# A change to a kernel

A Trainium2 kernel in raw Bass. Each change is traced through the code before it is run; then its result is given, and at the end why.

## The inputs

From the reference program:

~~~python
kernel_name = 'mk_conv_attn_hybrid_d2_conv_nhwc512_r4_eaf68a'
~~~

The reference program's inputs, by name, type and shape:

~~~text
x: float32 [16, 16, 16, 128]
L0_conv_w_qkv: float32 [1536, 128]
L0_conv_pos_embedding: float32 [15, 15]
L0_conv_w_out: float32 [128, 512]
L0_conv_b_out: float32 [128]
L1_attn_w_qkv: float32 [128, 384]
L1_attn_b_qkv: float32 [384]
L1_attn_w_out: float32 [128, 128]
L1_attn_b_out: float32 [128]
L1_ffn_router_w: float32 [8, 128]
L1_ffn_router_b: float32 [8]
L1_ffn_fc1_w: float32 [8, 512, 128]
L1_ffn_fc1_b: float32 [8, 512]
L1_ffn_fc2_w: float32 [8, 128, 256]
L1_ffn_fc2_b: float32 [8, 128]
~~~

## The kernel

This version passes the check below. Parts that the changes do not touch are left out, as marked.

~~~python
import numpy as np
import concourse.bass as bass
from concourse import mybir
from contextlib import ExitStack
B, C = 16, 128
TOK = 256
NTOK = B * TOK
H0, D0 = 16, 32
NCH = H0 * D0 // 128
WIN = 64
NWIN = TOK // WIN
H1, D1 = 8, 16
PAD1 = 32
QK1 = 2 * C
W1COLS = 2 * QK1 + H1 * PAD1
E, HID, TOPK = 8, 256, 2
NFC = E * HID // 128
TS = 256
NS = TS // 128
REGION = NTOK
NULL_ROW = E * REGION
NT = (TOPK * NTOK - E) // TS + E
ROW = C + 2
WT = 4 * 128 + 2 * C + 5
STG = 4
XB = 6
YB = 3
GRP = 512
NGRP = NTOK // GRP
MAXT = NTOK // TS
PBUFS = 4
AU, BU = 4, 8
GU = 10
QUAD = 4
PTBUFS = 6
SCALE0 = D0 ** -0.5
SCALE1 = C ** -0.5
EPS = 1e-5
C0_DMAS, C1_DMAS, F_DMAS = (2 + NCH) * 16, 22 * 16, 16
GN_FIRST = B // 4
class Image:
    def __init__(self, j, half, par):
        self.j, self.half, self.par = j, half, par
    def cols(self, width):
        return slice(self.j * width, (self.j + 1) * width)
def wait(eng, sem, value):
    if value <= 0:
        return
    eng.wait_ge(sem, value)
def chunk_use(n):
    return n + n // NCH
def value_use(pr):
    return (NCH + 1) * pr + NCH
def steps_back(J, prev, n, back):
    k = n - back
    if k >= 0:
        return [] if J is None else [(J, k)]
    return [] if prev is None else [(prev, k + BU)]
def four_heads(J, prev, n):
    return [(x, k - QUAD + 1) for x, k in steps_back(J, prev, n, 3)] if n % QUAD == 2 else []
def turned(J, prev, n):
    if n % 2:
        return []
    u = n // 2 - 1
    return [(x, u % AU) for x in ((J if u >= 0 else prev),) if x is not None]
def applied(J, prev, n):
    return turned(J, prev, n - 1) if n % 2 else []
def collected(J, prev, n):
    if n % 2:
        return []
    return applied(J, prev, n - 1) if n else ([] if prev is None else [(prev, 2)])
def values_made(G, A, n):
    if n % NCH:
        return []
    return [(x, (n // NCH - 1) % 2) for x in ((G if n else A),) if x is not None]
def hybrid_kernel(nc, x_tok, x_ch, w0, wo0, bo0, pos, mask, ident_d, gmat_d, sel_d, iota_d,
                  w1, bq1, bk1, bv1, wo1, bo1, rw, rb, f1, f1b, f2, f2b, out):
    f32, f32r, u32 = mybir.dt.float32, mybir.dt.float32r, mybir.dt.uint32
    ALU, ACT, AX = mybir.AluOpType, mybir.ActivationFunctionType, mybir.AxisListType
    ctx = ExitStack()
    with ctx:
        def sb(name, shape, dt=f32):
            return ctx.enter_context(nc.sbuf_tensor(name, shape, dt))
        def sem(name):
            return ctx.enter_context(nc.semaphore(name))
        def sem2(name):
            return [sem(f"{name}{p}") for p in range(2)]
        ident = sb("ident", [128, 128])
        t2f = sb("t2f", [C, TOK])
        gmat = t2f[:, 0:128]
        masks = t2f[:, 128:256].rearrange("p (r x y) -> p r x y", r=2, x=8)
        posr = sb("posr", [128, 8, 8])
        bias0 = sb("bias0", [128, 2, 8, 8])
        half = sb("half", [128, B])
        wo0s = sb("wo0s", [128, NCH, C])
        bo0s = sb("bo0s", [128, 2, C])
        wo1s = sb("wo1s", [128, 2, C])
        bo1s = sb("bo1s", [128, 2, C])
        bq1s = sb("bq1s", [C, 2])
        bq1x = sb("bq1x", [C, 2])
        bk1s = sb("bk1s", [C, 2])
        is_low = sb("is_low", [128, 1])
        bq1l = sb("bq1l", [C, 2])
        bv1s = sb("bv1s", [128, 2])
        rws = sb("rws", [C, E])
        rbs = sb("rbs", [128, 2, E])
# ... lines 107 to 113 left out
        spare = sb("spare", [128, NT, NS])
        ones = sb("ones", [128, 128])
        later = sb("later", [128, 128])
        laterf = sb("laterf", [128, 128], mybir.dt.int32)
        ebase = sb("ebase", [128, E])
# ... lines 119 to 128 left out
        both = sb("both", [128, 2, 2, E])
# ... lines 130 to 138 left out
        with ExitStack() as first:
            def sf(name, shape):
                return first.enter_context(nc.sbuf_tensor(name, shape, f32))
# ... lines 142 to 149 left out
        def sa_(name, shape, dt=f32):
            return attention.enter_context(nc.sbuf_tensor(name, shape, dt))
        w0h = sa_("w0h", [C, 2 * NCH * 128], f32r)
        w0l = sa_("w0l", [C, 2 * NCH * 128], f32r)
        wvh = sa_("wvh", [C, H0 * D0], f32r)
# ... lines 155 to 216 left out
        slots = nc.dram_tensor("slots", (NULL_ROW + TS, ROW), f32).ap()
        ysl = nc.dram_tensor("ysl", (TOPK * NTOK + NT * TS, C), f32).ap()
        def bank(name):
            return ctx.enter_context(nc.psum_tensor(name, [128, 512], f32))
        pG, pM, pSA, pSB, pTA, pTB, pOA, pOB = (bank(n) for n in ("pG", "pM", "pSA", "pSB", "pTA", "pTB", "pOA", "pOB"))
        d_x = [sem(f"d_x{n}") for n in range(4)]
        d_c0 = sem("d_c0")
# ... lines 224 to 228 left out
        z_half, z_kv, z_low = sem("z_half"), sem2("z_kv"), sem("z_low")
        c_w0h, c_w0l, c_wvh, c_wvl, c_w1s, c_w1h, c_w1l, c_bq, c_bias = (
            sem(n) for n in ("c_w0h", "c_w0l", "c_wvh", "c_wvl", "c_w1s", "c_w1h", "c_w1l", "c_bq", "c_bias"))
        gn_st, gn_ag, gn_sq, gn_e2, gn_mm, gn_cp, gn_q, gn_v, gn_eps, gn_pow = (
            sem(n) for n in ("gn_st", "gn_ag", "gn_sq", "gn_e2", "gn_mm", "gn_cp", "gn_q", "gn_v", "gn_eps", "gn_pow"))
        x_c, x_s, x_h, x_l = sem("x_c"), sem("x_s"), sem("x_h"), sem("x_l")
        g_mm, g_ev = sem("g_mm"), sem("g_ev")
        sa_mm, sa_add, sa_max, sa_sub, sa_exp, sa_sum, sa_rcp, sa_nrm = (
            sem(n) for n in ("sa_mm", "sa_add", "sa_max", "sa_sub", "sa_exp", "sa_sum", "sa_rcp", "sa_nrm"))
        ta_mm, ta_ev, oa_mm, oa_ev = (sem(n) for n in ("ta_mm", "ta_ev", "oa_mm", "oa_ev"))
        sb_mm, sb_max, sb_exp, sb_rcp, sb_nrm = (sem(n) for n in ("sb_mm", "sb_max", "sb_exp", "sb_rcp", "sb_nrm"))
        tb_mm, tb_ev, ob_mm, ob_ev = (sem(n) for n in ("tb_mm", "tb_ev", "ob_mm", "ob_ev"))
# ... lines 241 to 271 left out
        LAGS = (2, 1, 0, -1, -2, -3, -4, -5)
        def peeled(i):
            return [Image(i + lag, (i + lag) // 2, (i + lag) % 2) if 0 <= i + lag < B else None for lag in LAGS]
        def pipeline(iteration, after=None):
            for i in range(-2, B + 5):
                iteration(*peeled(i))
                if after is not None:
                    after(i)
        def draining(A, M, Bm):
            if A is None and M is not None and M.j == B - 1:
                return 0
            return 1 if M is None and Bm is not None else None
        def rows_landed(eng):
            for b in range(YB):
                eng.wait_ge(y_dma[b], 16 * NS * ((NT - 1 - b) // YB + 1))
        def projection(J, use):
            return pM if J.j < 2 and use % 2 else pG
        def projection_read(J, use):
            return J.j * GU + use - (1 if J.j < 2 else 0)
        GN_PARTS = (range(0, GN_FIRST), range(GN_FIRST, B))
        block = ctx.enter_context(nc.Block())
        @block.sync
        def _(sp):
# ... lines 295 to 322 left out
            def iteration(X, G, A, M, Bm, R, L, K):
                if A is not None:
                    wait(sp, m_t, A.j - 1)
                if A is not None:
                    sp.dma_start(xt[:, A.par, :, :],
                                 xt_v[:, A.j:A.j + 1, :, :].rearrange("p b s c -> p (b s) c"))\
                      .then_inc(xt_dma[A.par], 16)
                if L is not None:
                    wait(sp, z_slot[L.par], L.half * 16)
                    sp.dma_start(slots_v[:, L.j:L.j + 1, :].rearrange("e b n -> e (b n)"),
                                 zeros_d.partition_broadcast(E)).then_inc(z_slot[L.par], 16)
                if R is not None:
                    sp.wait_ge(r_t, R.j + 1)
                    sp.dma_start(res2[:, R.cols(TOK)], t2[:, :, :].rearrange("p s c -> p (s c)")).then_inc(res_dma, 16)
            def after(i):
                if i == B:
                    sp.wait_ge(sa_mm, B * AU)
                    sp.wait_ge(oa_mm, B * AU)
                    sp.dma_start(fw[:, :, 0:4 * 128], f1.rearrange("p (e k) -> p e k", e=E)).then_inc(d_fw, 16)
                    sp.dma_start(fw[:, :, 4 * 128:4 * 128 + 2 * C], f2.rearrange("p (e k) -> p e k", e=E)).then_inc(d_fw, 16)
                    sp.dma_start(fw[:, :, WT - 5:WT - 1], f1b.rearrange("p (e k) -> p e k", e=E)).then_inc(d_fw, 16)
                    sp.dma_start(fw[:, :, WT - 1], f2b.rearrange("e c -> c e"), allow_slow_non_contiguous=True)\
                      .then_inc(d_fw, 16)
            pipeline(iteration, after)
# ... lines 347 to 367 left out
        def _(pool):
            pool.memset(half[:, :], -0.5).then_inc(z_half, 1)
            pool.wait_ge(z_half, 1)
            pool.memset(v0[:, 0, :, :, :, :, :], 0.0).then_inc(z_kv[0], 1)
            pool.memset(ones[:, :], 1.0).then_inc(z_pool, 1)
            def group_roots(part):
                t = slice(GN_PARTS[part].start, GN_PARTS[part].stop)
                pool.wait_ge(gn_eps, part + 1)
                pool.tensor_tensor(grs[:, t], gsq[:, t], half[:, t], ALU.pow).then_inc(gn_pow, 1)
                pool.wait_ge(gn_pow, part + 1)
            group_roots(0)
            def iteration(X, G, A, M, Bm, R, L, K):
                if X is not None and X.j == GN_FIRST:
                    group_roots(1)
                if X is not None and X.j == 1:
# ... lines 383 to 387 left out
                    pool.iota(ebase[:, :], [[REGION, E]], base=0, channel_multiplier=0,
                              allow_small_or_imprecise_dtypes=True).then_inc(z_pool, 1)
                    pool.iota(step_n[:, :], [[TS, MAXT]], base=0, channel_multiplier=0, allow_small_or_imprecise_dtypes=True)
                    pool.iota(tile_n[:, :], [[1, NT]], base=0, channel_multiplier=0, allow_small_or_imprecise_dtypes=True)
                    pool.iota(row_n[:, :], [[128, NS]], base=0, channel_multiplier=1, allow_small_or_imprecise_dtypes=True)
                    pool.iota(spare[:, :, :], [[TS, NT], [128, NS]], base=TOPK * NTOK, channel_multiplier=1,
                              allow_small_or_imprecise_dtypes=True)
                    pool.iota(upto[:, :, :], [[1, E], [-1, E]], base=0, channel_multiplier=0,
                              allow_small_or_imprecise_dtypes=True).then_inc(z_pool, 1)
                for n in range(8):
                    if n == 0 and M is not None:
# ... lines 399 to 423 left out
                    if n == 6 and K is not None:
# ... lines 425 to 427 left out
                        pool.wait_ge(q_slot, K.j + 1)
                    if n == (7 if Bm is not None else 4) and L is not None:
                        if L.j == 0:
                            pool.wait_ge(z_pool, 4)
# ... lines 432 to 454 left out
                    if X is not None and n == 4:
                        pool.wait_ge(x_h, X.j + 1)
                        pool.tensor_tensor(xnl[:, X.par, :], xns[:, :], xnh[:, X.par, :].bitcast(f32),
                                           ALU.subtract).then_inc(x_l, 1)
                    if n == (7 if Bm is not None else 4) and L is not None:
                        for k in range(2):
                            pool.tensor_copy(rec[:, L.par, :, k, 0:C], tn2[:, L.par, :, :])
# ... lines 462 to 481 left out
        def _(a):
# ... lines 483 to 485 left out
            a.wait_ge(d_w0, 16)
            a.activation(w0h[:, :], w0s, ACT.Copy).then_inc(c_w0h, 1)
            a.wait_ge(d_wv, 16)
            a.activation(wvh[:, :], wvs, ACT.Copy).then_inc(c_wvh, 1)
            def iteration(X, G, A, M, Bm, R, L, K):
                def keys_or_queries(n):
                    a.wait_ge(g_mm, G.j * GU + (chunk_use(n) + 1))
                    if n < NCH:
                        wait(a, sa_mm, (G.j - 1) * AU)
                        a.activation(k0[:, G.par, n, :], projection(G, chunk_use(n))[:, 0:TOK], ACT.Copy).then_inc(g_ev, 1)
                    else:
                        wait(a, sa_mm, (G.j - 1) * AU)
                        if G.j < 2:
                            a.wait_ge((c_wvl, c_w1l)[G.j], 1)
                        a.activation(q0[:, G.par, n - NCH, :], projection(G, chunk_use(n))[:, 0:TOK], ACT.Copy,
                                     scale=SCALE0).then_inc(g_ev, 1)
                for n in range(8):
                    if Bm is not None and n == 0:
# ... lines 504 to 507 left out
                    if R is not None and n == 3:
                        a.wait_ge(ob_mm, R.j * BU + BU)
                        wait(a, r_o, R.j)
                        for g in range(2):
                            last = a.activation(o1[:, g, :], pOB[:, g * TOK:(g + 1) * TOK], ACT.Identity,
                                                bias=bv1s[:, g:g + 1])
                        last.then_inc(ob_ev, 1)
# ... lines 515 to 526 left out
                    for J, pr in values_made(G, A, n):
                        a.wait_ge(g_mm, J.j * GU + (value_use(pr) + 1))
                        if J.j < 2:
                            a.wait_ge(z_kv[J.j], 1)
                        wait(a, oa_mm, (J.j - 1) * AU)
                        for w in range(2):
                            for half_ in range(2):
                                last = a.activation(
                                    v0[WIN * half_:WIN * half_ + WIN, J.par, 2 * pr + w, :, :, half_, :],
                                    projection(J, value_use(pr))[WIN * w:WIN * w + WIN, :]
                                    .rearrange("p (j b r d) -> p j b r d", j=2, b=2, d=D0)[:, :, half_, :, :], ACT.Copy)
                        last.then_inc(g_ev, 1)
                    if M is not None and n == 7:
                        a.wait_ge(m_q, M.j + 1)
# ... lines 541 to 565 left out
                    if Bm is not None:
# ... lines 567 to 570 left out
                        for qc in range(2):
                            last = a.activation(pb[:, b, qc, :], (pSB, pSA)[n % 2][:, qc * TOK:(qc + 1) * TOK], ACT.Exp,
                                                bias=mxb[:, b, qc:qc + 1], accum_out=smb[:, b, qc:qc + 1])
                        last.then_inc(sb_exp, 1)
                    if X is not None and n == 3:
                        wait(a, g_mm, (X.j - 1) * GU)
                        a.wait_ge(x_s, X.j + 1)
                        a.activation(xnh[:, X.par, :], xns[:, :], ACT.Copy).then_inc(x_h, 1)
# ... lines 579 to 585 left out
                    for J, u in turned(A, M, n):
                        wait(a, ta_mm, J.j * AU + (u + 1))
                        wait(a, oa_mm, J.j * AU + (u - 1))
                        a.activation(pta[:, u % 2, :], pTA[:, :], ACT.Copy).then_inc(ta_ev, 1)
            def after(i):
                if i == -1:
# ... lines 592 to 608 left out
            def weights(t):
                if t >= STG:
                    a.wait_ge(y_ev, t - STG + 1)
                e = a.value_load(t_exp[0:1, t:t + 1], min_val=0, max_val=E - 1)
                a.activation(ws[:, t % STG, :], fw[:, bass.ds(e, 1), :].rearrange("p a k -> p (a k)"), ACT.Copy)\
                 .then_inc(e_w, 1)
            def gate(t):
                a.wait_ge(e_w, t + 1)
                a.wait_ge(e_h1, t + 1)
                wait(a, e_gat, t - 1)
                for c in range(2):
                    last = a.activation(sil[:, t % 2, c, :], (pSA, pSB)[t % 2][:, c * TS:(c + 1) * TS], ACT.Silu,
                                        bias=ws[:, t % STG, WT - 5 + c:WT - 4 + c])
                last.then_inc(e_sil, 1)
            def evict(t):
                a.wait_ge(e_y, t + 1)
                wait(a, y_T, t - 1)
                a.activation(yt[:, t % 2, :], (pOB, pOA)[t % 2][:, 0:TS], ACT.Identity,
                             bias=ws[:, t % STG, WT - 1:WT]).then_inc(y_ev, 1)
            weights(0)
# ... lines 629 to 640 left out
        def _(v):
# ... lines 642 to 656 left out
            def group_variance(images, part):
                t = slice(images.start, images.stop)
                v.wait_ge(gn_mm, part)
                v.tensor_copy(gsum[:, t, :], pOB[:, 2 * t.start:2 * t.stop].rearrange("p (b t) -> p b t", t=2))\
                 .then_inc(gn_cp, 1)
                v.wait_ge(gn_cp, part)
                v.tensor_tensor(gsq[:, t], gsum[:, t, 0], gsum[:, t, 0], ALU.mult).then_inc(gn_q, 1)
                v.wait_ge(gn_q, part)
                v.tensor_tensor(gsq[:, t], gsum[:, t, 1], gsq[:, t], ALU.subtract).then_inc(gn_v, 1)
                v.wait_ge(gn_v, part)
                v.tensor_scalar(gsq[:, t], gsq[:, t], EPS, None, ALU.add).then_inc(gn_eps, 1)
            statistics(GN_PARTS[0], 1)
            group_variance(GN_PARTS[0], 1)
            v.wait_ge(c_w0h, 1)
            v.tensor_tensor(w0l[:, :], w0s, w0h[:, :].bitcast(f32), ALU.subtract).then_inc(c_w0l, 1)
            v.wait_ge(c_wvh, 1)
            v.tensor_tensor(wvl[:, :], wvs, wvh[:, :].bitcast(f32), ALU.subtract).then_inc(c_wvl, 1)
# ... lines 674 to 680 left out
            v.wait_ge(z_pool, 3)
            v.tensor_scalar(later[:, :], laterf[:, :], 0.0, None, ALU.is_gt).then_inc(z_later, 1)
            def iteration(X, G, A, M, Bm, R, L, K):
                def reciprocal_b(n):
                    b = n % PBUFS
                    v.wait_ge(sb_exp, Bm.j * BU + (n + 1))
                    wait(v, sb_nrm, Bm.j * BU + (n + 1 - PBUFS))
                    v.reciprocal(rcb[:, b, :], smb[:, b, :]).then_inc(sb_rcp, 1)
                for n in range(8):
# ... lines 690 to 779 left out
                    if Bm is not None:
                        bank, b1 = (pSB, pSA)[n % 2], n % PBUFS
                        v.wait_ge(sb_mm, Bm.j * BU + (n + 1))
                        v.tensor_reduce(mxb[:, b1, :], bank[:, :].rearrange("p (a k) -> p a k", a=2), AX.X, ALU.max,
                                        negate=True).then_inc(sb_max, 1)
                    if M is not None and n == 3:
                        for s in range(2):
# ... lines 787 to 790 left out
                    if A is not None and n % 4 == 0:
                        if A.j == 0 and n == 0:
                            v.wait_ge(c_bias, 1)
                        for u, bank in ((n // 2, pSA), (n // 2 + 1, pTA)):
                            v.wait_ge(sa_mm, A.j * AU + (u + 1))
                            wait(v, ta_mm, (A.j - 1) * AU + (u + 1))
                            v.tensor_tensor(pa[:, u, :, :].rearrange("p (r c) k -> p r c k", r=2),
                                            bank[:, :].rearrange("p (r c k) -> p r c k", r=2, c=NCH),
                                            bias0[:, :, :, :].rearrange("p r x y -> p r (x y)").unsqueeze(2)
                                            .to_broadcast([128, 2, NCH, WIN]), ALU.add).then_inc(sa_add, 1)
                    if M is not None and n == 4:
                        wait(v, m_T, M.j)
# ... lines 803 to 814 left out
                    if A is not None and n % 2 == 0:
                        u = n // 2
                        b = u % 2
                        v.wait_ge(sa_add, A.j * AU + (u + 1))
                        v.tensor_reduce(mxa[:, b, :], pa[:, u, :, :], AX.X, ALU.max).then_inc(sa_max, 1)
                    if Bm is not None and n % 2 == 0:
# ... lines 821 to 854 left out
            def after(i):
                if i == -1:
                    v.wait_ge(c_w1h, 1)
                    v.tensor_tensor(w1l[:, :], w1p[:, :], w1h[:, :].bitcast(f32), ALU.subtract).then_inc(c_w1l, 1)
                    group_variance(GN_PARTS[1], 2)
                    v.wait_ge(d_c0, C0_DMAS)
                    v.tensor_reduce(is_low[:, :], ident[:, :].rearrange("p (r t d) -> p t r d", t=2, d=D1)[:, 1, :, :],
                                    AX.XY, ALU.add).then_inc(z_low, 1)
                    v.wait_ge(z_low, 1)
                    v.wait_ge(c_bq, 1)
                    v.tensor_tensor(bq1l[:, :], bq1x[:, :], is_low[:, :].to_broadcast([C, 2]), ALU.mult).then_inc(z_low, 1)
# ... lines 866 to 901 left out
            v.wait_ge(t_chain, 12)
            v.tensor_scalar(t_row[:, :], first_row[:, :], float(NULL_ROW), None, ALU.min).then_inc(t_drow, 1)
            def use_of_tiles():
                v.tensor_tensor(own[:, :, :], iota[:, :].unsqueeze(1).to_broadcast([128, NT, E]),
                                of_e[:, :].unsqueeze(2).to_broadcast([128, NT, E]), ALU.is_equal).then_inc(t_chain, 1)
                v.wait_ge(t_chain, 13)
                v.tensor_tensor(ownn[:, :, :], own[:, :, :], cnt[:, :].unsqueeze(1).to_broadcast([128, NT, E]),
                                ALU.mult).then_inc(t_chain, 1)
                v.wait_ge(t_chain, 14)
                v.tensor_reduce(left[:, :], ownn[:, :, :], AX.X, ALU.add).then_inc(t_chain, 1)
                v.wait_ge(t_chain, 15)
                v.tensor_tensor(left[:, :], left[:, :], within[:, :], ALU.subtract).then_inc(t_chain, 1)
                v.wait_ge(t_chain, 16)
                v.tensor_tensor(valid[:, :, :], left[:, :].unsqueeze(2).to_broadcast([128, NT, NS]),
                                row_n[:, :].unsqueeze(1).to_broadcast([128, NT, NS]), ALU.is_gt).then_inc(t_chain, 1)
                v.wait_ge(t_chain, 17)
                v.tensor_tensor(unused[:, :, :], valid[:, :, :], spare[:, :, :],
                                ALU.mult).then_inc(t_chain, 1)
                v.wait_ge(t_chain, 18)
                v.tensor_tensor(unused[:, :, :], spare[:, :, :], unused[:, :, :],
                                ALU.subtract).then_inc(t_valid, 1)
            def tokens(t):
                v.wait_ge(e_xT, t + 1)
                wait(v, e_h2, t - 1)
                v.tensor_copy(xs[:, t % 2, :], pG[:, 0:TS]).then_inc(e_x, 1)
            def gated(t):
                v.wait_ge(e_h2, t + 1)
                v.wait_ge(e_sil, t + 1)
                wait(v, e_y, t - 1)
                for c in range(2):
                    last = v.scalar_tensor_tensor(act[:, t % 2, c, :], (pTA, pTB)[t % 2][:, c * TS:(c + 1) * TS],
                                                  ws[:, t % STG, WT - 3 + c:WT - 2 + c], sil[:, t % 2, c, :],
                                                  ALU.add, ALU.mult)
                last.then_inc(e_gat, 1)
            def rows_out(t):
                v.wait_ge(x_dma[t % XB], 16 * (t // XB + 1))
                wait(v, y_dma[t % YB], 16 * NS * (t // YB))
                wait(v, e_dst, 2 * t)
                v.tensor_tensor(dsf[:, :], xt2[:, t % XB, :, C + 1].bitcast(u32), valid[:, t, :], ALU.mult)\
                 .then_inc(e_dst, 1)
                v.wait_ge(e_dst, 2 * t + 1)
                v.tensor_tensor(dst[:, t % YB, :], dsf[:, :], unused[:, t, :], ALU.add).then_inc(e_dst, 1)
            def weighted(t):
                v.wait_ge(y_T, t + 1)
                v.tensor_tensor(yo[:, t % YB, :, :], pM[:, 0:TS].rearrange("p (s c) -> p s c", s=NS),
                                xt2[:, t % XB, :, C:C + 1].to_broadcast([128, NS, C]), ALU.mult).then_inc(y_w, 1)
            v.wait_ge(t_dexp, 1)
            tokens(0)
            use_of_tiles()
            v.wait_ge(t_valid, 1)
            for t in range(NT + 2):
                if t + 1 < NT:
                    tokens(t + 1)
                if 0 <= t - 2:
                    rows_out(t - 2)
                if t < NT:
                    gated(t)
                if 0 <= t - 2:
                    weighted(t - 2)
            for g in range(NGRP):
                if g == 0:
                    v.wait_ge(res_dma, 16 * B)
                v.wait_ge(y_in[g // 2], 64)
                v.tensor_tensor(yc[:, 0, g, :], yc[:, 0, g, :], res2[:, g * GRP:(g + 1) * GRP], ALU.add).then_inc(o_one, 1)
        @block.tensor
        def _(pe):
            def split_product(out_, wh, wl, xh, xl):
                pe.matmul(out_, wh, xh, start=True, stop=False)
                pe.matmul(out_, wl, xh, start=False, stop=False)
                return pe.matmul(out_, wh, xl, start=False, stop=True)
            def group_means(part):
                images = GN_PARTS[part]
                pe.wait_ge(gn_e2, part + 1)
                pe.matmul(pOB[:, 2 * images.start:2 * images.stop], gmat,
                          gmv[:, images.start:images.stop, :].rearrange("p b t -> p (b t)"),
                          start=True, stop=True).then_inc(gn_mm, 1)
            pe.wait_ge(d_gm, 16)
            group_means(0)
            def iteration(X, G, A, M, Bm, R, L, K):
                def keys_or_queries(n):
                    if n == 0:
                        pe.wait_ge(x_l, G.j + 1)
                        if G.j == 0:
                            pe.wait_ge(c_w0l, 1)
                        if G.j == 1:
                            pe.wait_ge(gn_cp, 1)
                            group_means(1)
                    wait(pe, g_ev, projection_read(G, chunk_use(n)))
                    c = NCH + n if n < NCH else n - NCH
                    split_product(projection(G, chunk_use(n))[:, 0:TOK], w0h[:, c * 128:(c + 1) * 128], w0l[:, c * 128:(c + 1) * 128],
                                  xnh[:, G.par, :], xnl[:, G.par, :]).then_inc(g_mm, 1)
                for n in range(8):
                    if Bm is not None:
                        if n == 0:
                            pe.wait_ge(m_qlo, Bm.j + 1)
                        wait(pe, sb_exp, Bm.j * BU + (n - 1))
                        if A is not None and n % 2 == 1:
                            pe.wait_ge(sa_add, A.j * AU + (n // 2 + 1))
                        r, g = PAD1 * (n % 4), n // 4
                        for qc in range(2):
                            for part in range(2):
                                mm = pe.matmul((pSB, pSA)[n % 2][:, qc * TOK:(qc + 1) * TOK],
                                               q1[r:r + PAD1, Bm.par, g, qc * 128:(qc + 1) * 128],
                                               k1[r:r + PAD1, Bm.par, part, g, :],
                                               start=(part == 0), stop=(part == 1))
                        mm.then_inc(sb_mm, 1)
                    if A is not None and n % 4 == 0:
                        u = n // 2
                        if u == 0:
                            pe.wait_ge(g_ev, A.j * GU + (chunk_use(2 * NCH - 1) + 1))
                        wait(pe, sa_add, A.j * AU + u)
                        wait(pe, ta_ev, A.j * AU + u - 1)
                        if Bm is not None:
                            wait(pe, sb_exp, Bm.j * BU + n)
                        for pr in range(2):
                            for c in range(NCH):
                                for r, bank in ((u, pSA), (u + 1, pTA)):
                                    for w in range(2):
                                        t = 128 * pr + WIN * w
                                        mm = pe.matmul(bank[WIN * w:WIN * w + WIN, (pr * NCH + c) * WIN:(pr * NCH + c + 1) * WIN],
                                                       q0[D0 * r:D0 * r + D0, A.par, c, t:t + WIN],
                                                       k0[D0 * r:D0 * r + D0, A.par, c, t:t + WIN], start=True, stop=True)
                                    if pr == 1 and c == NCH - 1:
                                        mm.then_inc(sa_mm, 1)
                    if G is not None and n % 2 == 1:
                        keys_or_queries(n)
                    for J, k in steps_back(Bm, R, n, 2):
                        wait(pe, sb_nrm, J.j * BU + (k + 1))
                        wait(pe, tb_ev, J.j * BU + k)
                        for kc in range(2):
                            for qc in range(2):
                                mm = pe.transpose(pTB[:, kc * TOK + qc * 128:kc * TOK + (qc + 1) * 128],
                                                  pb[:, k % PBUFS, qc, kc * 128:(kc + 1) * 128], ident[:, :])
                        mm.then_inc(tb_mm, 1)
                    if G is not None and n % 2 == 0:
                        keys_or_queries(n)
                    for J, k in four_heads(Bm, R, n):
                        wait(pe, tb_ev, J.j * BU + (k + QUAD))
                        if k == 0:
                            if J.j == 0:
                                pe.wait_ge(gn_cp, 2)
                                pe.wait_ge(d_c0, C0_DMAS)
                            wait(pe, ob_ev, J.j)
                            wait(pe, m_vev, J.j + 1)
                        for kc in range(2):
                            for h in range(k, k + QUAD):
                                r, g = D1 * 2 * (h % 4), h // 4
                                mm = pe.matmul(pOB[r:r + PAD1, g * TOK:(g + 1) * TOK],
                                               v1[:, J.par, kc, h * PAD1:(h + 1) * PAD1], ptb[:, (J.j * BU + h) % PTBUFS, kc, :],
                                               start=(kc == 0), stop=(kc == 1))
                                if kc == 1:
                                    mm.then_inc(ob_mm, 1)
                    if R is not None and n == 4:
                        pe.wait_ge(ob_ev, R.j + 1)
                        if A is not None:
                            pe.wait_ge(oa_ev, A.j * AU + 1)
                        else:
                            pe.wait_ge(oa_ev, B * AU)
                            pe.wait_ge(r_f, R.j)
                        for s in range(2):
                            for g in range(2):
                                mm = pe.matmul(pOA[:, s * C:(s + 1) * C], o1[:, g, s * 128:(s + 1) * 128],
                                               wo1s[:, g, :], start=(g == 0), stop=(g == 1))
                        mm.then_inc(r_o, 1)
                    if M is not None and n in (5, 6):
                        if n == 5:
                            pe.wait_ge(m_lo, M.j + 1)
                            if M.j == 0:
                                pe.wait_ge(c_w1l, 1)
                        else:
                            pe.wait_ge(m_klo, M.j + 1)
                        for g in range(2):
                            c = (QK1 if n == 5 else 0) + g * 128
                            mm = split_product(pM[:, g * TOK:(g + 1) * TOK], w1h[:, c:c + 128], w1l[:, c:c + 128],
                                               t1h[:, :], t1l[:, :])
                        mm.then_inc(m_k if n == 5 else m_q, 1)
                    for J, u in applied(A, M, n):
                        if u == 0:
                            pe.wait_ge(g_ev, J.j * GU + GU)
                        wait(pe, ta_ev, J.j * AU + (u + 1))
                        wait(pe, oa_ev, J.j * AU + u)
                        if R is not None and n == 5:
                            pe.wait_ge(r_t, R.j + 1)
                        if R is not None and n == 7:
                            pe.wait_ge(r_f, R.j + 1)
                        for w in range(NWIN):
                            for jj in range(2):
                                t = (w // 2 * 2 + jj) * 128 + w % 2 * WIN
                                mm = pe.matmul(pOA[WIN * jj:WIN * jj + WIN, w * WIN:(w + 1) * WIN],
                                               v0[:, J.par, w, jj, u, :, :].rearrange("p a d -> p (a d)"),
                                               pta[:, u % 2, t:t + WIN], start=True, stop=True)
                        mm.then_inc(oa_mm, 1)
                    if M is not None and n == 2:
                        pe.wait_ge(oa_ev, M.j * AU + AU)
                        if L is not None:
                            pe.wait_ge(r_lgev, L.j + 1)
                        else:
                            wait(pe, m_vev, M.j)
                        if K is not None:
                            pe.wait_ge(q_place, K.j + 1)
                        for s in range(2):
                            for c in range(NCH):
                                mm = pe.matmul(pM[:, s * C:(s + 1) * C], o0[:, c, s * 128:(s + 1) * 128],
                                               wo0s[:, c, :], start=(c == 0), stop=(c == NCH - 1))
                        mm.then_inc(m_o, 1)
                    for J, u in turned(A, M, n):
                        wait(pe, sa_nrm, J.j * AU + (u + 1))
                        wait(pe, ta_ev, J.j * AU + u)
                        if A is not None and n % 4 == 0:
                            pe.wait_ge(sa_add, A.j * AU + n // 2 + 2)
                        for jj in range(4):
                            mm = pe.transpose(pTA[:, jj * 128:(jj + 1) * 128],
                                              pa[:, u, 2 * jj:2 * jj + 2, :].rearrange("p h k -> p (h k)"),
                                              ident[:, :])
                        mm.then_inc(ta_mm, 1)
                    if M is not None and n == 4:
                        pe.wait_ge(m_tn, M.j + 1)
                        for s in range(2):
                            mm = pe.transpose(pM[:, s * 128:(s + 1) * 128], tn1[:, s, :], ident[:, :])
                        mm.then_inc(m_T, 1)
                    if R is not None and n == 6:
                        pe.wait_ge(r_tn, R.j + 1)
                        if A is not None:
                            pe.wait_ge(oa_ev, A.j * AU + 2)
                        for s in range(2):
                            mm = pe.transpose(pOA[:, s * 128:(s + 1) * 128], tn2[:, R.par, s, :], ident[:, :])
                        mm.then_inc(r_T, 1)
                    if M is not None and n == 7:
                        pe.wait_ge(m_qlo, M.j + 1)
                        for s in range(2):
                            mm = split_product(pM[:, s * TOK:(s + 1) * TOK], t1h[:, s * 128:(s + 1) * 128],
                                               t1l[:, s * 128:(s + 1) * 128], w1h[:, 2 * QK1:], w1l[:, 2 * QK1:])
                        mm.then_inc(m_v, 1)
                    if G is not None and n % NCH == NCH - 1:
                        pr = n // NCH
                        if G.j == 0:
                            pe.wait_ge(c_wvl, 1)
                        pe.wait_ge(g_ev, projection_read(G, value_use(pr)))
                        split_product(projection(G, value_use(pr))[:, :], xnh[:, G.par, pr * 128:(pr + 1) * 128],
                                      xnl[:, G.par, pr * 128:(pr + 1) * 128], wvh[:, :], wvl[:, :]).then_inc(g_mm, 1)
                    if L is not None and n == 1:
                        pe.wait_ge(r_f, L.j + 1)
                        if Bm is not None:
                            pe.wait_ge(m_vev, Bm.j + 1)
                        else:
                            wait(pe, r_lgev, L.j)
                            wait(pe, r_f, L.j + 1)
                        for s in range(2):
                            mm = pe.matmul(pM[:, s * E:(s + 1) * E], t2f[:, s * 128:(s + 1) * 128], rws[:, :],
                                           start=True, stop=True)
                        mm.then_inc(r_lg, 1)
                    if K is not None and n == 1:
                        pe.wait_ge(q_a1, K.j + 1)
                        if L is None:
                            wait(pe, q_place, K.j)
                            pe.wait_ge(r_lgev, B)
                        if K.j == 0:
                            pe.wait_ge(z_pool, 1)
                            pe.wait_ge(z_later, 1)
                        pe.matmul(pM[:, 2 * E:4 * E], later[:, :], both[:, K.par, :, :].rearrange("p s e -> p (s e)"),
                                  start=True, stop=False)
                        pe.matmul(pM[:, 2 * E:4 * E], ones[:, :], ahead[:, :, :].rearrange("p s e -> p (s e)"),
                                  start=False, stop=True).then_inc(q_pos, 1)
            pipeline(iteration)
            pe.wait_ge(t_tot, 1)
            pe.wait_ge(q_place, B)
            pe.matmul(pM[:, 0:E], ones[:, :], total[:, :], start=True, stop=True).then_inc(t_mm, 1)
            def turn_tokens(t):
                pe.wait_ge(x_dma[t % XB], 16 * (t // XB + 1))
                wait(pe, e_x, t)
                for n in range(NS):
                    mm = pe.transpose(pG[:, n * 128:(n + 1) * 128], xt2[:, t % XB, n, 0:C], ident[:, :])
                mm.then_inc(e_xT, 1)
            def hidden(t, first_piece, bank, done):
                for c in range(2):
                    w = slice((first_piece + c) * 128, (first_piece + c + 1) * 128)
                    mm = pe.matmul(bank[:, c * TS:(c + 1) * TS], ws[:, t % STG, w], xs[:, t % 2, :],
                                   start=True, stop=True)
                mm.then_inc(done, 1)
            def projected(t):
                y = (pOB, pOA)[t % 2]
                pe.wait_ge(e_gat, t + 1)
                wait(pe, y_ev, t - 1)
                for c in range(2):
                    w = slice(4 * 128 + c * C, 4 * 128 + (c + 1) * C)
                    mm = pe.matmul(y[:, 0:TS], ws[:, t % STG, w], act[:, t % 2, c, :], start=(c == 0), stop=(c == 1))
                mm.then_inc(e_y, 1)
            def turn_rows(t):
                pe.wait_ge(y_ev, t + 1)
                if t == 0:
                    pe.wait_ge(t_cnt, 1)
                wait(pe, y_w, t)
                for n in range(NS):
                    mm = pe.transpose(pM[:, n * 128:(n + 1) * 128], yt[:, t % 2, n * 128:(n + 1) * 128], ident[:, :])
                mm.then_inc(y_T, 1)
            turn_tokens(0)
            for t in range(NT + 2):
                if t < NT:
                    pe.wait_ge(e_w, t + 1)
                    pe.wait_ge(e_x, t + 1)
                    wait(pe, e_sil, t - 1)
                    hidden(t, 0, (pSA, pSB)[t % 2], e_h1)
                    wait(pe, e_gat, t - 1)
                    hidden(t, 2, (pTA, pTB)[t % 2], e_h2)
                if t + 1 < NT:
                    turn_tokens(t + 1)
                if 0 <= t - 1 < NT:
                    projected(t - 1)
                if 0 <= t - 2:
                    turn_rows(t - 2)
def kernel(x, L0_conv_w_qkv, L0_conv_pos_embedding, L0_conv_w_out, L0_conv_b_out, L1_attn_w_qkv, L1_attn_b_qkv,
           L1_attn_w_out, L1_attn_b_out, L1_ffn_router_w, L1_ffn_router_b, L1_ffn_fc1_w, L1_ffn_fc1_b,
           L1_ffn_fc2_w, L1_ffn_fc2_b):
    import concourse.bacc as bacc
    from concourse.bass_utils import run_bass_kernel_spmd
    def host(a):
        return np.asarray(a)
    xr = np.roll(host(x), (-4, -4), axis=(1, 2))
    xw = xr.reshape(B, 2, 8, 2, 8, C).transpose(0, 1, 3, 2, 4, 5).reshape(NTOK, C)
    q = np.arange(WIN)
    ul = (q[:, None] >= 32) != (q[None, :] >= 32)
    lr = (q[:, None] % 8 >= 4) != (q[None, :] % 8 >= 4)
    mask = np.zeros((128, 2, WIN), np.float32)
    mask[WIN:, 0][lr] = -1e30
    mask[:WIN, 1][ul] = -1e30
    mask[WIN:, 1][ul | lr] = -1e30
    eye = np.eye(128, dtype=np.float32)
    gmat = np.kron(np.eye(32), np.full((4, 4), 0.25)).astype(np.float32)
    sel = np.zeros((128, E, 128), np.float32)
    for e in range(E):
        sel[[e, 32 + e], e, :] = 1.0
    iota = np.tile(np.arange(E, dtype=np.float32), (128, 1))
    def padded(a):
        a = a.reshape((H1, D1) + a.shape[1:])
        return np.concatenate([a, np.zeros_like(a)], axis=1).reshape((H1 * PAD1,) + a.shape[2:])
    w1 = host(L1_attn_w_qkv)
    bq = host(L1_attn_b_qkv)
    def twice(a):
        a = a.reshape(a.shape[:-1] + (2, 1, 64))
        return np.concatenate([a, a], axis=-2).reshape(a.shape[:-3] + (QK1,))
    arrays = {
        "x_tok": xw,
        "x_ch": xw.T,
        "w0": host(L0_conv_w_qkv).T,
        "wo0": host(L0_conv_w_out).T,
        "bo0": np.stack([host(L0_conv_b_out)] * 2),
        "pos": host(L0_conv_pos_embedding)[:, ::-1],
        "mask": mask.reshape(128, 2 * WIN),
        "ident": eye,
        "gmat": gmat,
        "sel": sel.reshape(128, E * 128),
        "iota": iota,
        "w1": np.concatenate([twice(w1[:, :C]), twice(w1[:, C:2 * C]), padded(w1[:, 2 * C:].T).T], axis=1),
        "bq1": twice(bq[0:C]).reshape(2, C).T,
        "bk1": twice(bq[C:2 * C]).reshape(2, C).T,
        "bv1": padded(bq[2 * C:]).reshape(2, 128).T,
        "wo1": padded(host(L1_attn_w_out)),
        "bo1": np.stack([host(L1_attn_b_out)] * 2),
        "rw": host(L1_ffn_router_w).T,
        "rb": np.stack([host(L1_ffn_router_b)] * 2),
        "f1": host(L1_ffn_fc1_w).reshape(2 * NFC * 128, C).T,
        "f1b": host(L1_ffn_fc1_b).reshape(2 * NFC, 128).T,
        "f2": host(L1_ffn_fc2_w).reshape(E, C, 2, 128).transpose(3, 0, 2, 1).reshape(128, NFC * C),
        "f2b": host(L1_ffn_fc2_b),
    }
    arrays = {n + "_dram": np.ascontiguousarray(a) for n, a in arrays.items()}
    nc = bacc.Bacc("TRN2", target_bir_lowering=False, num_devices=1)
    args = [nc.dram_tensor(n, a.shape, mybir.dt.from_np(a.dtype), kind="ExternalInput").ap()
            for n, a in arrays.items()]
    out = nc.dram_tensor("out_dram", (NTOK, C), mybir.dt.float32, kind="ExternalOutput").ap()
# ... lines 1272 to 1276 left out
~~~

## The check

Each version is built for the chip and then run in the instruction-level simulator with its race detector on. The run must end, and the outputs must be finite and agree with the reference within bounds. A version can fail by a data race, a semaphore race, a deadlock, NaN or inf, wrong values, a read of memory that it has not written, or a refusal by the build. The simulator fills memory that was never written with NaN and refuses most reads of bytes that still belong to an earlier tile.

## Change 1, to the kernel above

~~~diff
--- before.py
+++ after.py
@@ -33,6 +33,8 @@
 GU = 10
 QUAD = 4
 PTBUFS = 6
+GATHER_AWAKE = 32
+AWAKE = 3
 SCALE0 = D0 ** -0.5
 SCALE1 = C ** -0.5
 EPS = 1e-5
@@ -969,6 +971,9 @@
                 pe.matmul(out_, wh, xh, start=True, stop=False)
                 pe.matmul(out_, wl, xh, start=False, stop=False)
                 return pe.matmul(out_, wh, xl, start=False, stop=True)
+            def keep_awake(bank, count):
+                for _ in range(count):
+                    pe.matmul(bank[:, :], w0h[:, 0:128], w0h[:, 0:512], start=True, stop=True)
             def group_means(part):
                 images = GN_PARTS[part]
                 pe.wait_ge(gn_e2, part + 1)
@@ -980,6 +985,9 @@
             def iteration(X, G, A, M, Bm, R, L, K):
                 def keys_or_queries(n):
                     if n == 0:
+                        if G.j == 0:
+                            pe.wait_ge(c_w0h, 1)
+                            keep_awake(pSB, 6)
                         pe.wait_ge(x_l, G.j + 1)
                         if G.j == 0:
                             pe.wait_ge(c_w0l, 1)
@@ -991,6 +999,18 @@
                     split_product(projection(G, chunk_use(n))[:, 0:TOK], w0h[:, c * 128:(c + 1) * 128], w0l[:, c * 128:(c + 1) * 128],
                                   xnh[:, G.par, :], xnl[:, G.par, :]).then_inc(g_mm, 1)
                 for n in range(8):
+                    if A is not None and M is not None and Bm is None:
+                        keep_awake(pSB, 1)
+                    if Bm is not None and A is not None and n % 4 == 0:
+                        wait(pe, sa_add, A.j * AU + n // 2)
+                        wait(pe, ta_ev, A.j * AU + n // 2 - 1)
+                        keep_awake(pTA, AWAKE)
+                    if G is None and Bm is not None and M is not None:
+                        if n > 0 or A is None:
+                            pe.wait_ge(g_ev, B * GU)
+                            keep_awake(pG, 2)
+                    elif A is None and R is not None:
+                        keep_awake(pG, 4)
                     if Bm is not None:
                         if n == 0:
                             pe.wait_ge(m_qlo, Bm.j + 1)
@@ -1105,6 +1125,8 @@
                                                wo0s[:, c, :], start=(c == 0), stop=(c == NCH - 1))
                         mm.then_inc(m_o, 1)
                     for J, u in turned(A, M, n):
+                        if J.j == 0:
+                            keep_awake(pSB, 12 if u == 0 else 2)
                         wait(pe, sa_nrm, J.j * AU + (u + 1))
                         wait(pe, ta_ev, J.j * AU + u)
                         if A is not None and n % 4 == 0:
@@ -1194,6 +1216,8 @@
                 for n in range(NS):
                     mm = pe.transpose(pM[:, n * 128:(n + 1) * 128], yt[:, t % 2, n * 128:(n + 1) * 128], ident[:, :])
                 mm.then_inc(y_T, 1)
+            for _ in range(GATHER_AWAKE):
+                pe.matmul(pOB[:, 0:128], ones[:, :], later[:, :], start=True, stop=True)
             turn_tokens(0)
             for t in range(NT + 2):
                 if t < NT:
~~~

### Trace

1. Hunks in diff order.
   - Constants `GATHER_AWAKE = 32`, `AWAKE = 3`.
   - `keep_awake(bank, count)`: dummy matmuls reading `w0h[:, 0:128]` and `w0h[:, 0:512]`, writing all 512 columns of a bank.
   - Projection, G.j = 0: wait `c_w0h` 1, then six dummies in pSB.
   - Top of slot n: one in pSB (A and M, no Bm); three in pTA at n = 0 and 4 (Bm and A) behind `sa_add` and `ta_ev`; two in pG (no G, with Bm and M) behind `g_ev`; four in pG (no A, with R).
   - `turned` loop, J.j = 0: 12 or 2 in pSB.
   - Before `turn_tokens(0)`: 32 matmuls of `ones` and `later` into pOB[:, 0:128].

2. Operand legality. `w0h` is [128, 1024] in f32r, so 0:128 and 0:512 lie inside it. Each output is 512 fp32 columns, which the Trainium skill's PSUM page gives as one bank. The value projection already uses a 512-column f32r moving operand, `wvh[:, :]`. `ones` and `later` are [128, 128] fp32, so their output is 128 columns. All are legal.

3. Is `w0h` written before the first dummy? At i = -1, G.j = 0, PE waits `c_w0h` for 1. ScalarE increments it on `a.activation(w0h[:, :], w0s, ACT.Copy).then_inc(c_w0h, 1)`. That closes the early reads.

4. pSB. The dummies run at i = -1 (six), at i = 0 for n = 2, 4, 6 (u = 0, 1, 2), and at i = 1 (one per slot, and two more at n = 0 for J = M, u = 3). Bm first exists at i = 2. In the pipeline, the printed readers of pSB are the Bm max and Exp, behind `sb_mm` and `sb_max`. The first Bm matmul into pSB has start=True and follows on PE; the skill states that matmuls start and complete in program order. No reader is in flight during the dummies.

5. pTA at n = 0, middle trip i = 5, A.j = 5. Earlier contents are the scores of image 4, u = 3, and the transpose of image 4, u = 2. The waits are `sa_add` >= 20 and `ta_ev` >= 19. The twentieth add is image 4's u = 3, and the nineteenth eviction is image 4's u = 2, so both reads are over. The u = 3 transpose of M comes later in this same slot.

6. pTA at n = 4, same trip. The waits are `sa_add` >= 22 and `ta_ev` >= 21. Score u = 1 has been added and transpose u = 0 of A has been evicted. The transpose u = 3 of M was the twentieth eviction. Real scores then overwrite the bank: columns (pr*4 + c)*64 run to 512, both partition halves are written, and start=True holds. No dummy value survives. The first trip, i = 2, uses 8/7 and 10/9 in the same pattern, and the last, i = 15, uses 60/59 and 62/61.

7. Can those earlier waits deadlock? They now stand before Bm's score matmul of the same slot. At n = 4, the adds for u = 0 and 1 come from VectorE's n = 0, and the eviction of u = 0 is at ScalarE's n = 2. In printed lines these need `sb_mm` no further than Bm slots 0 and 2, already issued. At n = 0 everything belongs to the previous iteration. Parts of both engines' `iteration` are left out; the printed lines form no cycle.

8. pG at i = 15. The wait `g_ev` >= 160 begins at n = 1. The 160th increment is image 15's value pr = 1: `values_made(None, A, 0)` gives (A, 1), at ScalarE's n = 0 ahead of Exp 0. It needs `g_mm` 160, issued at PE i = 14, n = 7, and `oa_mm` 56, long met. At n = 0 the guard `if n > 0 or A is None` skips the dummy. Its threshold is reachable and all reads of pG are then over. The dummies at i = 16, 17, 18 follow that wait. Later, `tokens` reads pG only after `e_xT`, set by a transpose issued afterward.

9. pOB before the gather. The last reader is ScalarE's bias step for R.j = 15, and PE has waited `ob_ev` for R.j + 1 = 16 at n = 4 of i = 18. `ones` and `later` were waited through `z_pool` and `z_later` at K.j = 0. Both are in the outer context, so they persist.

10. Is `w0h` still intact for late dummies? It is allocated by `sa_`, from the `attention` stack, as the first of its printed tiles. The before-version last reads it in projections of G.j = 15, i = 14. The new code reads it at i = 15, 16, 17 and 18.

11. What may overwrite those bytes? On SP, `after(i)` at i == B = 16 runs `sp.wait_ge(sa_mm, B * AU)` and `sp.wait_ge(oa_mm, B * AU)`, then DMAs into `fw`. Those are waits for the last score and value matmuls, 64 and 64. They are the kind of guard needed if `fw` takes over attention memory. `fw` holds 8 x 773 fp32, 24,736 bytes per partition; `w0h` takes 4,096.

12. When do the waits release? `sa_mm` reaches 64 at i = 15. `oa_mm` reaches 64 at i = 16, n = 1: `applied(None, M, 1)` gives M = 15, u = 3. After that PE still issues dummies reading `w0h`: two in each slot n = 2..7 of i = 16, and four in each of eight slots of i = 17 and of i = 18, 12 + 32 + 32 = 76 matmuls. Their reads carry no semaphore, and SP waits on nothing later. Before the change the same waits covered `w0h`, since `q0` and `k0` came from its products.

13. Do `fw` and `w0h` share bytes? The allocation of `fw`, the closing of `attention` and the order of later tiles are in omitted lines, so the overlap is not shown. The printed facts point toward it: SP waits for attention to end before loading weights, and the tile read late is at the head of the printed attention allocations. If they overlap, a DMA write and PE reads of the same SBUF bytes are unordered. The skill describes DMA and engine ports as separate, so no port ordering helps. Dummy results are discarded, so the outputs would stay right and the race detector would be what objects.

14. Weighing. The banks are closed by `sa_add`, `ta_ev`, `g_ev` and `ob_ev`; no deadlock is visible and no dummy value reaches an output. The one open place is the late read of `w0h` against the `fw` load. It would be met at i = 16 onward as an SBUF data race. The forecast is that race, with real uncertainty because the placement of `fw` is not printed.

Verdict before the run: it fails with a data race (chance of passing: 40 in 100).

### Result

The version passed the check. It also gave the right result on a Trainium2 chip.

## Why change 1 passed

A near version failed with a data race:

~~~text
PsumBankConflict: PSUM bank conflict (core 0): Activation READ(pG) and the earlier PE WRITE(pG) both use PSUM bank 0, partitions 0-31, and nothing orders them: the earlier instruction is PE instruction #3795 and engine Activation is only synchronized with PE instructions through #3790.
Prior Instruction I-14069 :  PE Matmult out=[dt.float32@pG_set:[[512, 128], [1, 512]]] in=[dt.float32r@w0h_set:[[1024, 128], [1, 512]], dt.float32r@w0h_set:[[1024, 128], [1, 128]]] start_tensor_calc=True stop_tensor_calc=True tile_size=(128, 128) tile_position=(0, 0) 
[cut]
~~~

From that version to this one:

~~~diff
--- before.py
+++ after.py
@@ -1007,7 +1007,7 @@
                         keep_awake(pTA, AWAKE)
                     if G is None and Bm is not None and M is not None:
-                        if n == 0 and A is not None:
-                            pe.wait_ge(g_ev, B * GU - 2)
-                        keep_awake(pG, 2)
+                        if n > 0 or A is None:
+                            pe.wait_ge(g_ev, B * GU)
+                            keep_awake(pG, 2)
                     elif A is None and R is not None:
                         keep_awake(pG, 4)
~~~

The easiest break is pG at the tail. At i = 15 there is no G, but ScalarE still owes image 15's last value eviction. `values_made(None, A, 0)` gives pr = 1, use 9, the 160th `g_ev`. The dummies write all of pG, so they must follow that read. `pe.wait_ge(g_ev, B * GU)`, 160, stands before every pair, and `if n > 0 or A is None` skips slot 0 of i = 15.

The near version waited for `B * GU - 2`, 158, at n = 0 only. That added nothing: before the use 9 matmul PE had already waited `projection_read(G, value_use(pr))` = 159. The 160th read stayed open, and the message reports an Activation read of pG against a PE write reading `w0h`, unordered. The likely pair is image 15's value eviction and a slot 0 dummy at i = 15; the message names no image. The deciding rule, from the message and the PSUM page, is that two engines must not use one bank and quadrant unordered.

The pG dummies at i = 17 and 18 follow the same wait in PE's order. pTA is held by `sa_add` and `ta_ev`, and pOB by `ob_ev` 16.

The trace in hindsight. Step 13 went wrong: "The printed facts point toward it". It assumed that `fw` lies over `w0h` because SP waits before loading `fw`. Those waits, `sa_mm` and `oa_mm` at `B * AU`, mark the last readers of `q0`, `k0`, `v0` and `pta`. They do not mark the end of all attention work. In the printed code PE still runs M's products for image 15 from `w1h` and `w1l` at n = 5 to 7 of i = 16, after the value matmul at n = 1 that brings `oa_mm` to 64. So the waits alone were weak evidence about `w0h`, whose placement is not printed. The passing run reports no such race.

Step 12's "SP waits on nothing later" was too broad: nothing stands between those two waits and the `fw` loads, but the printed SP code still waits on `r_t` at i = 17 and 18. Its count of 76 is right. Step 8 had the decisive 160 correct but did not note that PE already held 159, which leaves exactly one read open. The second risk, the `w0h` overlap, is not seen in the passing version.

To carry over. When filler matmuls are added to a PSUM bank as a pipeline drains, count the bank's last eviction and check that the wait reaches it, not a value that the engine has already waited for. A wait before a load shows which readers it covers, not which tiles share its bytes.
